# A change to a kernel

A Trainium2 kernel in raw Bass. Each change is traced through the code before it is run; then its result is given, and at the end why.

## The inputs

From the reference program:

~~~python
kernel_name = 'mk_metaformer_d1_conv_nchw256_2f6f80'
~~~

The reference program's inputs, by name, type and shape:

~~~text
x: float32 [16, 256, 32, 32]
L0_conv_codebook: float32 [2048, 256]
L0_ffn_W_gat: float32 [256, 16]
L0_ffn_att_src: float32 [4, 4]
L0_ffn_att_dst: float32 [4, 4]
L0_ffn_b_gat: float32 [16]
L0_ffn_ln_gamma: float32 [16]
L0_ffn_ln_beta: float32 [16]
L0_ffn_W1: float32 [4, 256, 512]
L0_ffn_b1: float32 [4, 512]
L0_ffn_W2: float32 [4, 512, 256]
L0_ffn_b2: float32 [4, 256]
L0_ffn_edge_index: int32 [2, 1048576]
~~~

## The kernel

This version passes the check below. Parts that the changes do not touch are left out, as marked.

~~~python
from contextlib import ExitStack
import concourse.bass as bass
from concourse import mybir
ALU = mybir.AluOpType
ACT = mybir.ActivationFunctionType
AX = mybir.AxisListType
F32 = mybir.dt.float32
BF16 = mybir.dt.bfloat16
F32R = mybir.dt.float32r
I32 = mybir.dt.int32
U32 = mybir.dt.uint32
RMAX = bass.bass_isa.ReduceOp.max
P = 128
BANK = 512
BIG = 2.0 ** 100
SPREAD = 60.0
PASSES = [(0, 0), (0, 1), (1, 0)]
NODE_BITS = 14
LOW_BITS = 7
CHUNK = 256
COUNTED = 88
TRUE = 40
GROUPS = 8
PLACES = 104
BATCH = 13
HOT = 8
KEYS = 10
V_PREP = 8 + 2 * (COUNTED + TRUE) // 8 - 2 + 9
ROUNDS_C = [(0, 3), (3, 6), (6, 9), (9, 11)]
HOT_AT = [(0, 3), (3, 6), (6, 9), (9, 11)]
BY_ACT = [1, 4, 7]
V_EXT = 1 + 2 * BATCH - 1 + 6
EXT_AT = [(0, 1)] + [(2 * q - 1, 2 * q + 1) for q in range(1, 7)] + [(13, 13)]
GROUP_LEAST = 2.0 ** -67
GATES = 44
class Tile:
    def __init__(self, j, r, unroll):
        self.j, self.r, self.unroll = j, r, unroll
    def back(self, n):
        return Tile(self.j, self.r - n, self.unroll)
    def slot(self, n):
        return self.r % n
    def n(self, per=1, plus=0):
        return self.j * (self.unroll * per) + (self.r * per + plus)
    def dmas(self, n, each=16):
        return self.j * (each * self.unroll // n) + each * (self.r // n + 1)
def held(eng, sem, value):
    eng.wait_ge(sem, value)
    eng.nop(nofuse=True)
def steps(eng, tiles, depth, step, unroll=4):
    first = -(-depth // unroll) * unroll
    for s in range(first):
        step(Tile(0, s, unroll), lambda k, s=s: 0 <= s - k < tiles)
    with eng.Fori(first // unroll, tiles // unroll) as j:
        for r in range(unroll):
            step(Tile(j, r, unroll), lambda k: True)
    for s in range(tiles, tiles + depth):
        step(Tile(tiles // unroll, s - tiles, unroll), lambda k, s=s: 0 <= s - k < tiles)
def metaformer(nc, x, cbT, cb, wgat, att, b_gat, gamma, beta, w1, b1, w2, b2, edges, out):
    M, D = x.shape
    NC = D // P
    K = cb.shape[0]
    _, NE, F = w1.shape
    FC = F // P
    NF = NE * FC
    HE = wgat.shape[1]
    HEADS = HE // NE
    E = edges.shape[1]
    NT = M // P
    G = BANK // P
    NG = M // BANK
    ET = E // P
    QN = K // BANK
    ROW = HE + 2 * HEADS
    SUM = HE + HEADS
    ST = HE + 3 * HEADS
    CHUNKS = E // P // CHUNK
    assert M == 1 << NODE_BITS and CHUNKS * 4 == NT
    CODES = CHUNKS * TRUE
    HB = COUNTED // HOT
    HV = 2 * HB - len(BY_ACT)
    GB = NT // GROUPS
    SB = PLACES // BATCH
    NB = GROUPS * SB
    t_d = nc.dram_tensor("t_scratch", [M, D], F32, kind="Internal").ap()
    tnT_d = nc.dram_tensor("tnT_scratch", [P, NC, M], F32, kind="Internal").ap()
    row_d = nc.dram_tensor("node_rows", [M, ROW], F32, kind="Internal").ap()
    st_d = nc.dram_tensor("node_states", [M, ST], F32, kind="Internal").ap()
    with ExitStack() as ctx:
        placed = {}
        def sb(name, shape, dt=F32):
            placed[name] = -(-nc.sbuf_base // 32) * 32
            return ctx.enter_context(nc.sbuf_tensor(name, shape, dt))
        def split_sb(name, over, at, words, **shape):
            a = nc.alloc_sbuf_tensor_at(name, [P, words], F32R, offset=placed[over] + 4 * at)[:]
            return a.rearrange("p (" + " ".join(shape) + ") -> p " + " ".join(shape), **shape)
        def ps(name, shape):
            return ctx.enter_context(nc.psum_tensor(name, shape, F32))
        def sem(name):
            return ctx.enter_context(nc.semaphore(name))
# ... lines 101 to 111 left out
        w1_s = sb("w1_s", [P, NC, NE, F])
        w2_s = sb("w2_s", [P, NF, D])
# ... lines 114 to 117 left out
        nrm3 = sb("nrm3", [3, K], BF16)
        b23 = sb("b23", [3, NE * D], BF16)
# ... lines 120 to 122 left out
        sc = room[:, NC * K:(NC + 2) * K].rearrange("p (b k) -> p b k", b=2)
        room2 = sb("room2", [P, 2 * 4 * D + 6 * 2 * D])
        def carve(at, words, **shape):
            a = room2[:, at:at + words]
            return a.rearrange("p (" + " ".join(shape) + ") -> p " + " ".join(shape), **shape)
# ... lines 128 to 134 left out
        mx = sb("mx", [P, 2, 8])
        ix = sb("ix", [P, 2, 8], U32)
# ... lines 137 to 142 left out
        T = sb("T", [P, NT, ROW])
# ... lines 144 to 178 left out
        S = room[:, 2 * K:2 * K + NT * ST].rearrange("p (i k) -> p i k", k=ST)
# ... lines 180 to 193 left out
        n3, rest, b2f, part = hv[0:3, 0:K], hv[0:3, K:2 * K], hv[0:3, 2 * K:2 * K + NE * D], hv[0:3, 3 * K:4 * K].bitcast(BF16)
# ... lines 195 to 204 left out
        banks = [ps(f"bank{i}", [P, BANK]) for i in range(8)]
# ... lines 206 to 209 left out
        wgt_ready msg_ready outer_ready sum_ps sum_ready e_chain m_chain m_exp""".split()
        s = {n: sem(n) for n in names}
        x_ld = [sem(f"x_ld{i}") for i in range(4)]
        zq_ld = [sem(f"zq_ld{i}") for i in range(2)]
        t_st = [sem(f"t_st{i}") for i in range(2)]
        tnT_st = [sem(f"tnT_st{i}") for i in range(2)]
        row_st = [sem(f"row_st{i}") for i in range(2)]
        ends_ld = sem("ends_ld")
        rows_ld = [sem(f"rows_ld{i}") for i in range(4)]
        tnG_ld = sem("tnG_ld")
        w1_ld, cb_hi_done, cb_lo_done, z_lo, ad_split, hot_sq, hot_asq, hot_act = (sem(n) for n in ("w1_ld", "cb_hi_done", "cb_lo_done", "z_lo", "ad_split", "hot_sq", "hot_asq", "hot_act"))
        tG_ld = [sem(f"tG_ld{i}") for i in range(2)]
        out_st = [sem(f"out_st{i}") for i in range(2)]
        g_chain, g_exp, g_sq = sem("g_chain"), sem("g_exp"), sem("g_sq")
        w_hi, w_lo, tn_hi, tn_lo, w_ps, gelu_out, h_hi, h_lo, y_ps, acc_done = (sem(n) for n in
            ("w_hi", "w_lo", "tn_hi", "tn_lo", "w_ps", "gelu_out", "h_hi", "h_lo", "y_ps", "acc_done"))
        GENERAL = general_path(nc, room, sem, banks, row_d, st_d, edges, ident, M, ROW, ST, HE, HEADS, ET, T, S, sums)
        T_v = T[:].rearrange("p i k -> p (i k)")
        adst_v = [a.rearrange("p i h -> p (i h)") for a in adst_p]
        ALL_T = 16 * NT // 2
        def by_act(h):
            return sum(b <= h for b in BY_ACT)
        def group_of(unit):
            return Tile(unit.j, unit.r // NE, unit.unroll // NE)
        block = ctx.enter_context(nc.Block())
        @block.sync
        def _(sp):
            sp.dma_start(cbT_s, cbT.rearrange("(c p) k -> p c k", p=P)).then_inc(s["wld"], 16)
            sp.dma_start(wg_s[:, :, 0:HE], wgat.rearrange("(c p) h -> p c h", p=P)).then_inc(s["wld"], 16)
            sp.dma_start(att_s[:], att.rearrange("(o a) h -> o a h", o=1).broadcast_to([P, 2, HE])).then_inc(s["wld"], 16)
            for k, v in enumerate((b_gat, gamma, beta)):
                sp.dma_start(gbb[:, k, :], v.rearrange("(o h) -> o h", o=1).broadcast_to([P, HE])).then_inc(s["wld"], 16)
            sp.dma_start(b2f, b2.rearrange("(o e) d -> o (e d)", o=1).broadcast_to([3, NE * D])).then_inc(s["wld"], 16)
            sp.dma_start(b1_s[:], b1).then_inc(s["wld"], 16)
            sp.dma_start(w2_s[:], w2.rearrange("e (c p) d -> p (e c) d", p=P)).then_inc(s["wld"], 16)
            edges_v = edges.rearrange("a (p e) -> p a e", p=P)
            def step(i, live):
                if live(0):
                    if live(4):
                        held(sp, s["t_ready"], i.back(4).n(1, 1))
                    sp.dma_start(xt[:, i.slot(4), :], x[bass.ds(i.n(P), P), :]).then_inc(x_ld[i.slot(4)], 16)
                    if i.r == 0:
                        if live(4):
                            held(sp, s["prep"], (i.j - 1) * V_PREP + KEYS)
                        sp.dma_start(ends[:], edges_v[:, :, bass.ds(i.j * CHUNK, CHUNK)]).then_inc(ends_ld, 16)
                if live(3):
                    k = i.back(3)
                    held(sp, s["t_ready"], k.n(1, 1))
                    sp.dma_start(t_d[bass.ds(k.n(P), P), :], tt[:, k.slot(2), :]).then_inc(t_st[k.slot(2)], 16)
                    held(sp, s["tnT_ready"], k.n(1, 1))
                    sp.dma_start(tnT_d[:, :, bass.ds(k.n(P), P)], tnT[:, k.slot(2), :, :]).then_inc(tnT_st[k.slot(2)], 16)
                    held(sp, s["h_evac"], k.n(1, 1))
                    sp.dma_start(row_d[bass.ds(k.n(P), P), :], T_v[:, bass.ds(k.n(ROW), ROW)]).then_inc(row_st[k.slot(2)], 16)
            steps(sp, NT, 3, step)
            sp.wait_ge(s["sc_ready"], NT * QN)
            sp.dma_start(w1_s[:], w1.rearrange("(c p) e f -> p c e f", p=P)).then_inc(w1_ld, 16)
            for q in t_st + tnT_st + row_st:
                sp.wait_ge(q, ALL_T)
            sp.dma_start(lastn[:], row_d[M - 1:M, :].broadcast_to([P, ROW])).then_inc(s["last_ld"], 16)
            sp.wait_ge(s["flag_ready"], 1)
            bad = sp.value_load(flag_i[0:1, 0:1], min_val=0, max_val=1)
            with sp.If(bad > 0):
                GENERAL.sync(sp)
            def unit(i, live):
                if live(0) and i.r % NE == 0:
                    g = group_of(i)
                    if live(NE):
                        held(sp, tn_lo, g.n(1, 0))
                    sp.dma_start(tnG, tnT_d[:, :, bass.ds(g.n(BANK), BANK)]).then_inc(tnG_ld, 16)
                    if live(2 * NE):
                        held(sp, acc_done, g.back(2).n(NE * G, G))
                    elif not live(1):
                        sp.wait_ge(g_chain, GATES)
                    sp.dma_start(tG[:, g.slot(2), :, :], t_d[bass.ds(g.n(BANK), BANK), :].rearrange("(k p) d -> p k d", p=P)).then_inc(tG_ld[g.slot(2)], 16)
                if live(3) and (i.r - 3) % NE == NE - 1:
                    g = group_of(i.back(3))
                    held(sp, acc_done, g.n(NE * G, NE * G))
                    sp.dma_start(out[bass.ds(g.n(BANK), BANK), :].rearrange("(k p) d -> p k d", p=P), acc[:, g.slot(2), :, :]).then_inc(out_st[g.slot(2)], 16)
            steps(sp, NG * NE, 3, unit, unroll=2 * NE)
            for q in out_st:
                sp.wait_ge(q, 16 * NG // 2)
        @block.gpsimd
        def _(pool):
# ... lines 293 to 307 left out
            pool.wait_ge(s["nrm_sq"], NC)
            pool.wait_ge(cb_hi_done, 1)
            pool.tensor_tensor(cb_p[1], cbT_s, cb_p[0].bitcast(F32), ALU.subtract).then_inc(cb_lo_done, 1)
            def step(i, live):
                if live(1):
                    k = i.back(1)
                    b = k.slot(2)
                    held(pool, s["ix_ready"], k.n(1, 1))
                    if live(3):
                        held(pool, s["z_diff"], k.back(2).n(1, 1))
                    pool.indirect_dma_start(out=zq[:, b, :], out_offset=None, in_=cb,
                                            in_offset=bass.IndirectOffsetOnAxis(ap=ix[:, b, 0:1], axis=0),
                                            bounds_check=K - 1, oob_is_err=False).then_inc(zq_ld[b], 16)
                    held(pool, zq_ld[b], k.dmas(2))
                    if live(3):
                        held(pool, s["z_st"], k.back(2).n(1, 1))
                    pool.tensor_tensor(zd[:, b, :], zq[:, b, :], xn[:, k.slot(4), :], ALU.subtract).then_inc(s["z_diff"], 1)
                    held(pool, s["z_diff"], k.n(1, 1))
                    if live(3):
                        held(pool, s["t_ready"], k.back(2).n(1, 1))
                    pool.tensor_tensor(zs[:, b, :], xn[:, k.slot(4), :], zd[:, b, :], ALU.add).then_inc(s["z_st"], 1)
                    held(pool, s["z_st"], k.n(1, 1))
                    if live(3):
                        held(pool, t_st[b], k.back(2).dmas(2))
                        held(pool, s["tn_ready"], k.back(2).n(1, 1))
                    pool.tensor_tensor(tt[:, b, :], xt[:, k.slot(4), :], zs[:, b, :], ALU.add).then_inc(s["t_ready"], 1)
# ... lines 334 to 338 left out
            def batch(i, live):
                if live(0):
                    if i.r % SB == 0:
                        held(pool, s["extract"], i.j * (2 * V_EXT) + ((i.r // SB + 1) * V_EXT + 1))
                    if live(4):
                        held(pool, s["msg_ready"], i.back(4).n(1, 1))
                    g = i.r // SB % 2
                    for t in range(BATCH):
                        c = i.r % SB * BATCH + t
                        pool.indirect_dma_start(out=rows[:, i.slot(4), t, :], out_offset=None, in_=row_d,
                                                in_offset=bass.IndirectOffsetOnAxis(ap=src_i[:, g, c:c + 1].bitcast(U32), axis=0),
                                                bounds_check=M - 1, oob_is_err=False).then_inc(rows_ld[i.slot(4)], 16)
# ... lines 351 to 357 left out
            pool.wait_ge(w_hi, 1)
            pool.tensor_tensor(w1_p[1], w1_s[:], w1_p[0].bitcast(F32), ALU.subtract).then_inc(w_lo, 1)
            pool.wait_ge(w_hi, 2)
            pool.tensor_tensor(w2_p[1], w2_s[:], w2_p[0].bitcast(F32), ALU.subtract).then_inc(w_lo, 1)
        @block.scalar
        def _(act):
            act.wait_ge(s["wld"], 16 * 9)
            for c in range(NC):
                act.activation(sc[:, c, :], cbT_s[:, c, :], ACT.Square).then_inc(s["nrm_sq"], 1)
            act.activation(cb_p[0], cbT_s, ACT.Copy).then_inc(cb_hi_done, 1)
            def low_rows(j, h):
                n = j * len(BY_ACT) + by_act(h)
                act.wait_ge(s["prep"], j * V_PREP + (V_PREP + 2))
                if h >= 2:
                    act.wait_ge(s["hot_used"], j * HB + (h - 1))
                elif not (isinstance(j, int) and j == 0):
                    act.wait_ge(s["hot_used"], j * HB + (h - 1))
                for t in range(HOT):
                    ins = act.activation(hotA[:, h % 2, :, t], iota[:], ACT.Square, bias=low_n[:, h * HOT + t:h * HOT + t + 1])
                ins.then_inc(hot_asq, 1)
                act.wait_ge(hot_asq, n)
                act.activation(hotA[:, h % 2, :, :], hotA[:, h % 2, :, :], ACT.Relu, bias=one_c[:], scale=-1.0).then_inc(hot_act, 1)
            def step(i, live):
                if live(0):
                    act.wait_ge(s["d_mv"], i.n(1, 1))
                    if live(2):
                        act.wait_ge(s["d_rstd"], i.back(2).n(1, 1))
                    act.activation(std[:, i.slot(2):i.slot(2) + 1], mv[:, i.slot(2), 1:2], ACT.Sqrt, bias=eps_c[:]).then_inc(s["a_std"], 1)
                if live(0):
                    b = i.slot(2)
                    act.wait_ge(s["pzT"], i.n(1, 1))
                    if live(2):
                        act.wait_ge(s["sc_ready"], i.back(2).n(QN, QN))
                    act.activation(zT[:, b, 0, :, :], banks[4][:, 0:D].rearrange("p (c t) -> p c t", c=NC), ACT.Copy).then_inc(s["zT_ready"], 1)
                k = i.back(2)
                if live(2):
                    b2_ = k.slot(2)
                    act.wait_ge(s["d_mv2"], k.n(1, 1))
                    if live(4):
                        act.wait_ge(s["d_rstd2"], k.back(2).n(1, 1))
                    act.activation(std2[:, b2_:b2_ + 1], mv2[:, b2_, 1:2], ACT.Sqrt, bias=eps_t[:]).then_inc(s["a_std2"], 1)
                def tn_evac():
                    act.wait_ge(s["ptT"], k.n(1, 1))
                    if live(4):
                        act.wait_ge(tnT_st[k.slot(2)], k.back(2).dmas(2))
                        act.wait_ge(s["h_ps"], k.back(2).n(1, 1))
                    act.activation(tnT[:, k.slot(2), :, :], banks[5][:, 0:D].rearrange("p (c t) -> p c t", c=NC), ACT.Copy).then_inc(s["tnT_ready"], 1)
                def row_evac():
                    act.wait_ge(s["h_ps"], k.n(1, 1))
                    act.activation(T_v[:, bass.ds(k.n(ROW), ROW)], banks[6][:, 0:ROW], ACT.Copy).then_inc(s["h_evac"], 1)
                if live(0):
                    for q in range(QN):
                        act.wait_ge(s["sc_ready"], i.n(QN, q + 1))
                        if live(2) and q == 0:
                            act.wait_ge(s["ix_ready"], i.back(2).n(1, 1))
                        act.activation(sc[:, b, q * BANK:(q + 1) * BANK], banks[q][:], ACT.Copy).then_inc(s["sc_evac"], 1)
                        if q == 0 and live(4) and HOT_AT[i.r][0] + 1 in BY_ACT:
                            low_rows(i.j - 1, HOT_AT[i.r][0] + 1)
                        if q == 1 and live(2):
                            tn_evac()
                        if q == 2 and live(2):
                            row_evac()
                elif live(2):
                    tn_evac()
                    row_evac()
# ... lines 423 to 428 left out
            def batch(i, live):
# ... lines 430 to 438 left out
                if live(0):
# ... lines 440 to 444 left out
                    for t in range(BATCH):
                        ins = act.activation(hotl[i.slot(4)][:, t, :], iota[:], ACT.Square, bias=lowg[:, g, c + t:c + t + 1])
                    ins.then_inc(hot_sq, 1)
                if live(2):
                    k = i.back(2)
# ... lines 450 to 454 left out
                if live(0):
                    act.wait_ge(hot_sq, i.n(1, 1))
                    act.activation(hotl[i.slot(4)], hotl[i.slot(4)], ACT.Relu, bias=one_c[:], scale=-1.0).then_inc(s["hot_l"], 1)
            steps(act, NB, 4, batch, unroll=2 * SB)
            act.wait_ge(s["m_exp"], 1)
            act.activation(tE[:], tE[:], ACT.Exp).then_inc(s["m_exp"], 1)
            act.activation(rk[:], rk[:], ACT.Exp).then_inc(s["m_exp"], 1)
            act.wait_ge(s["flag_ready"], 1)
            bad = act.value_load(flag_i[0:1, 0:1], min_val=0, max_val=1)
            with act.If(bad > 0):
                GENERAL.scalar(act)
            act.wait_ge(w1_ld, 16)
            act.activation(w1_p[0], w1_s[:], ACT.Copy).then_inc(w_hi, 1)
            act.wait_ge(g_chain, 1)
            act.activation(w2_p[0], w2_s[:], ACT.Copy).then_inc(w_hi, 1)
            act.wait_ge(g_sq, 1)
            act.activation(g2[:], g1[:], ACT.Sqrt, bias=eps_t[:]).then_inc(g_sq, 1)
            act.wait_ge(g_exp, 1)
# ... lines 473 to 494 left out
        def _(pe):
            pe.wait_ge(s["nrm_sq"], NC)
            pe.wait_ge(s["const"], 12)
            for q in range(QN):
                for c in range(NC):
                    mm = pe.matmul(banks[q][0:3, :], halves[:], sc[:, c, q * BANK:(q + 1) * BANK], start=c == 0, stop=c == NC - 1)
            mm.then_inc(s["nrm_ps"], 1)
            pe.wait_ge(s["n_chain"], QN + 2 * 9)
            pe.wait_ge(s["prep"], 2)
            pe.wait_ge(cb_lo_done, 1)
            pe.wait_ge(s["fold"], 2 * NC)
            pe.matmul(banks[7][:, 0:NT], zero_b[:], zero_b[:], start=True, stop=False, skip_group_check=True)
            def counts(j, first, last):
                for h in range(first, last):
                    pe.wait_ge(s["hot_ready"], j * HV + (2 * (h + 1) - by_act(h)))
                    if h in BY_ACT:
                        pe.wait_ge(hot_act, j * len(BY_ACT) + by_act(h))
                    for t in range(HOT):
                        mm = pe.matmul(banks[7][:, 0:NT], hotA[:, h % 2, :, t], hotB[:, h % 2, :, t], start=False, stop=False, skip_group_check=True)
                    mm.then_inc(s["hot_used"], 1)
            def step(i, live):
                if live(0):
                    pe.wait_ge(s["xn_ready"], i.n(1, 1))
                    if live(1):
                        pe.wait_ge(z_lo, i.back(1).n(1, 1))
                    for c in range(NC):
                        mm = pe.transpose(banks[4][:, c * P:(c + 1) * P], xn[:, i.slot(4), c * P:(c + 1) * P], ident[:])
                    mm.then_inc(s["pzT"], 1)
                k = i.back(2)
                def tn_transposed():
                    pe.wait_ge(s["tn_ready"], k.n(1, 1))
                    if live(3):
                        pe.wait_ge(s["tnT_ready"], k.back(1).n(1, 1))
                    for c in range(NC):
                        mm = pe.transpose(banks[5][:, c * P:(c + 1) * P], tn[:, k.slot(2), c * P:(c + 1) * P], ident[:])
                    mm.then_inc(s["ptT"], 1)
                def node_row():
                    pe.wait_ge(s["tnT_ready"], k.n(1, 1))
                    if live(3):
                        pe.wait_ge(s["h_evac"], k.back(1).n(1, 1))
                    for c in range(NC):
                        mm = pe.matmul(banks[6][:, 0:ROW], tnT[:, k.slot(2), c, :], wg_s[:, c, :], start=c == 0, stop=c == NC - 1)
                    mm.then_inc(s["h_ps"], 1)
                if live(0):
                    h0, h1 = HOT_AT[i.r] if live(4) else (0, 0)
                    pe.wait_ge(s["zT_ready"], i.n(1, 1))
                    for q in range(QN):
                        if q == 2:
                            counts(i.j - 1, h0, min(h0 + 1, h1))
                            if live(2):
                                tn_transposed()
                        if live(1):
                            pe.wait_ge(s["sc_evac"], i.back(1).n(QN, q + 1))
                        if q == 3 and live(2):
                            node_row()
                        cols = slice(q * BANK, (q + 1) * BANK)
                        pe.matmul(banks[q][:], ones3[:], nrm3[:, cols], start=True, stop=False)
                        for a, b in PASSES:
                            if q == 0 and a == 1:
                                pe.wait_ge(z_lo, i.n(1, 1))
                            for c in range(NC):
                                mm = pe.matmul(banks[q][:], zT[:, i.slot(2), a, c, :], cb_p[b][:, c, cols], start=False, stop=(a, c) == (1, NC - 1))
                        mm.then_inc(s["sc_ready"], 1)
                    counts(i.j - 1, min(h0 + 1, h1), h1)
                elif live(2):
                    tn_transposed()
                    node_row()
            steps(pe, NT, 3, step)
            counts(CHUNKS - 1, 0, HB)
            pe.matmul(banks[7][:, 0:NT], zero_b[:], zero_b[:], start=False, stop=True, skip_group_check=True).then_inc(s["cnt_ps"], 1)
            pe.wait_ge(ad_split, 2)
            def batch(i, live):
                if live(1):
# ... lines 568 to 639 left out
        def _(v):
            def split(dst, src, n, chain, at):
                for k in range(3):
                    v.tensor_copy(part[:, 0:n], rest[:, 0:n] if k else src).then_inc(chain, 1)
                    at += 1
                    v.wait_ge(chain, at)
                    if k == 0:
                        v.tensor_scalar(dst[:], part[:, 0:n], sel3[:, 0:1], None, ALU.mult).then_inc(chain, 1)
                    else:
                        v.scalar_tensor_tensor(out=dst[:], in0=part[:, 0:n], scalar=sel3[:, k:k + 1], in1=dst[:], op0=ALU.mult, op1=ALU.add).then_inc(chain, 1)
                    v.tensor_tensor(rest[:, 0:n], rest[:, 0:n] if k else src, part[:, 0:n], ALU.subtract).then_inc(chain, 1)
                    at += 2
                    v.wait_ge(chain, at)
                return at
            v.memset(over[:], 0.0).then_inc(s["prep"], 1)
            v.memset(zero_b[:], 0.0).then_inc(s["prep"], 1)
            v.wait_ge(s["nrm_ps"], 1)
            for q in range(QN):
                v.tensor_copy(n3[:, q * BANK:(q + 1) * BANK], banks[q][0:3, :]).then_inc(s["n_chain"], 1)
            v.wait_ge(s["n_chain"], QN)
            v.wait_ge(s["const"], 12)
            v.tensor_scalar(xor_i[:], xor_i[:], 2 * NODE_BITS - 3, None, ALU.logical_shift_left).then_inc(s["extract"], 1)
            at = split(nrm3, n3, K, s["n_chain"], QN)
            v.wait_ge(s["wld"], 16 * 9)
            for c in range(NC):
                v.tensor_tensor(prod[:, c, :, :], wg_s[:, c, 0:HE].unsqueeze(1).broadcast_to([P, 2, HE]), att_s[:], ALU.mult).then_inc(s["fold"], 1)
            v.wait_ge(s["fold"], NC)
            for c in range(NC):
                v.tensor_reduce(wg_s[:, c, HE:], prod[:, c, :, :].rearrange("p a (h e) -> p (a h) e", h=HEADS), AX.X, ALU.add).then_inc(s["fold"], 1)
            split(b23, b2f, NE * D, s["n_chain"], at)
            class Prep:
                def __init__(self):
                    self.n = 2
                def did(self, j, ins):
                    ins.then_inc(s["prep"], 1)
                    self.n += 1
                    return self.n
                def wait(self, j, n):
                    held(v, s["prep"], j * V_PREP + n)
            prep = Prep()
            done = {}
            def sort_out(j, r, h0, h1):
                n = [2 * h0]
                def between():
                    if n[0] < 2 * h1:
                        one_hot(j - 1, n[0] // 2, n[0] % 2)
                        n[0] += 1
                if r == 0:
                    prep.n = 2
                    held(v, ends_ld, j * 16 + 16)
                    src, dst = ends[:, 0, :], ends[:, 1, :]
                    prep.did(j, v.tensor_tensor(any_i[:], src, dst, ALU.bitwise_or))
                    n1 = prep.did(j, v.tensor_scalar(code_i[:], dst, NODE_BITS, 1 << 2 * NODE_BITS, ALU.logical_shift_left, ALU.bitwise_or))
                    prep.did(j, v.tensor_scalar(gone[:], src, float(M), None, ALU.is_ge))
                    n2 = prep.did(j, v.tensor_scalar(keyc[:], dst, 1.0, None, ALU.add))
                    prep.wait(j, n1)
                    n3_ = prep.did(j, v.tensor_tensor(code_i[:], code_i[:], src, ALU.bitwise_or))
                    prep.wait(j, n2)
                    n4 = prep.did(j, v.tensor_tensor(keyc[:], keyc[:], gone[:], ALU.mult))
                    prep.wait(j, n3_)
                    done["t"] = prep.did(j, v.scalar_tensor_tensor(out=keyt[:], in0=any_i[:], scalar=float(M), in1=code_i[:].bitcast(F32), op0=ALU.is_lt, op1=ALU.mult))
                    prep.wait(j, n4)
                    done["c"] = prep.did(j, v.scalar_tensor_tensor(out=keyc[:], in0=dst, scalar=float(M), in1=keyc[:], op0=ALU.is_lt, op1=ALU.mult))
                    assert prep.n == KEYS
                for k in range(*ROUNDS_C[r]):
                    prep.wait(j, done["c"])
                    done["c"] = prep.did(j, v.max(gotc[:, 8 * k:8 * k + 8], keyc[:]))
                    if k < TRUE // 8:
                        prep.wait(j, done["t"])
                        done["t"] = prep.did(j, v.max(gott[:, 8 * k:8 * k + 8], keyt[:]))
                    else:
                        between()
                    if k < COUNTED // 8 - 1:
                        prep.wait(j, done["c"])
                        done["c"] = prep.did(j, v.match_replace(keyc[:], gotc[:, 8 * k:8 * k + 8], keyc[:], 0.0))
                    if k < TRUE // 8 - 1:
                        prep.wait(j, done["t"])
                        done["t"] = prep.did(j, v.match_replace(keyt[:], gott[:, 8 * k:8 * k + 8], keyt[:], 0.0))
                    else:
                        between()
                while n[0] < 2 * h1:
                    between()
            def finish(j):
# ... lines 723 to 737 left out
                prep.wait(j, n)
            def one_hot(j, h, half):
                if half == 0 and h in BY_ACT:
                    return
                if half == 0 or h in BY_ACT:
                    if h >= 2:
                        held(v, s["hot_used"], j * HB + (h - 1))
                    elif not (isinstance(j, int) and j == 0):
                        held(v, s["hot_used"], j * HB)
                dst, bits = ((hotA, low), (hotB, blk))[half]
                v.tensor_tensor(dst[:, h % 2, :, :], iotab[:], bits[:, h * HOT:(h + 1) * HOT].unsqueeze(1).broadcast_to([P, P, HOT]), ALU.is_equal).then_inc(s["hot_ready"], 1)
            def one_hots(j, first, last):
                for h in range(first, last):
                    one_hot(j, h, 0)
                    one_hot(j, h, 1)
            def step(i, live):
                k2 = i.back(2)
                c = k2.slot(2)
                h0, h1 = HOT_AT[i.r] if live(0) and live(4) else (0, 0)
                b = i.slot(2)
                if live(0):
                    held(v, x_ld[i.slot(4)], i.dmas(4))
                    v.bn_stats(stat[:, b, :], xt[:, i.slot(4), :]).then_inc(s["d_stat"], 1)
                if h1:
                    one_hot(i.j - 1, h0, 0)
                if live(0):
                    held(v, s["d_stat"], i.n(1, 1))
                    if live(2):
                        held(v, s["xn_ready"], i.back(2).n(1, 1))
                        held(v, s["a_std"], i.back(2).n(1, 1))
                    v.bn_aggr(mv[:, b, :], stat[:, b, :]).then_inc(s["d_mv"], 1)
                if h1:
                    one_hot(i.j - 1, h0, 1)
                if live(2):
                    held(v, s["t_ready"], k2.n(1, 1))
                    v.bn_stats(stat2[:, c, :], tt[:, c, :]).then_inc(s["d_stat2"], 1)
                if live(0):
                    held(v, s["a_std"], i.n(1, 1))
                    v.reciprocal(rstd[:, b:b + 1], std[:, b:b + 1]).then_inc(s["d_rstd"], 1)
                    held(v, s["d_rstd"], i.n(1, 1))
                    v.tensor_scalar(xn[:, i.slot(4), :], xt[:, i.slot(4), :], mv[:, b, 0:1], rstd[:, b:b + 1], ALU.subtract, ALU.mult).then_inc(s["xn_ready"], 1)
                if live(2):
                    held(v, s["d_stat2"], k2.n(1, 1))
                    if live(4):
                        held(v, s["tn_ready"], k2.back(2).n(1, 1))
                    v.bn_aggr(mv2[:, c, :], stat2[:, c, :]).then_inc(s["d_mv2"], 1)
                if live(1):
                    k = i.back(1)
                    held(v, s["sc_evac"], k.n(QN, QN))
                    v.max(mx[:, k.slot(2), :], sc[:, k.slot(2), :]).then_inc(s["d_mx"], 1)
                if live(0):
                    held(v, s["zT_ready"], i.n(1, 1))
                    v.tensor_tensor(zT[:, b, 1, :, :], banks[4][:, 0:D].rearrange("p (c t) -> p c t", c=NC), zT[:, b, 0, :, :].bitcast(F32), ALU.subtract).then_inc(z_lo, 1)
                if live(2):
                    held(v, s["a_std2"], k2.n(1, 1))
                    v.reciprocal(rstd2[:, c:c + 1], std2[:, c:c + 1]).then_inc(s["d_rstd2"], 1)
                if live(1):
                    k = i.back(1)
                    held(v, s["d_mx"], k.n(1, 1))
                    if live(3):
                        held(v, zq_ld[k.slot(2)], k.back(2).dmas(2))
                    v.max_index(ix[:, k.slot(2), :], mx[:, k.slot(2), :], sc[:, k.slot(2), :]).then_inc(s["ix_ready"], 1)
                if live(2):
                    held(v, s["d_rstd2"], k2.n(1, 1))
                    if live(4):
                        held(v, s["ptT"], k2.back(2).n(1, 1))
                    v.tensor_scalar(tn[:, c, :], tt[:, c, :], mv2[:, c, 0:1], rstd2[:, c:c + 1], ALU.subtract, ALU.mult).then_inc(s["tn_ready"], 1)
                if live(0):
                    sort_out(i.j, i.r, h0 + 1, h1)
                if live(0) and i.r == 3:
                    finish(i.j)
            steps(v, NT, 3, step)
            v.wait_ge(s["h_evac"], NT)
            v.tensor_reduce(gm[:, 0, :], T[:, :, HE:SUM].rearrange("p i h -> p h i"), AX.X, ALU.max).then_inc(s["node"], 1)
            v.tensor_reduce(gm[:, 2, :], T[:, :, HE:SUM].rearrange("p i h -> p h i"), AX.X, ALU.min).then_inc(s["node"], 1)
            v.wait_ge(s["node"], 2)
            v.tensor_scalar(gm[:, 1, :], gm[:, 2, :], -1.0, None, ALU.mult).then_inc(s["node"], 1)
            v.tensor_copy(adst[:], T[:, :, SUM:ROW]).then_inc(s["node"], 1)
            v.tensor_copy(adst_p[0], T[:, :, SUM:ROW]).then_inc(ad_split, 1)
            v.wait_ge(ad_split, 1)
            v.tensor_tensor(adst_p[1], T[:, :, SUM:ROW], adst_p[0].bitcast(F32), ALU.subtract).then_inc(ad_split, 1)
            one_hots(CHUNKS - 1, 0, HB)
            class Extract:
                def did(self, g, ins):
                    ins.then_inc(s["extract"], 1)
                    self.n += 1
                def wait(self, g):
                    held(v, s["extract"], g[0] * (2 * V_EXT) + (g[1] * V_EXT + 1 + self.n))
            ex = Extract()
            def extract(g, q, half):
                if q == 0 and half == 0:
                    ex.n = 0
                    ex.wait(g)
                    ex.did(g, v.tensor_scalar(left.bitcast(I32), codes.bitcast(I32), xor_i[:, bass.ds(g[0] * 2 + g[1], 1)], None, ALU.bitwise_xor))
                a, b = EXT_AT[q]
                mid = (a + b + 1) // 2
                for k in range(a, mid) if half == 0 else range(mid, b):
                    ex.wait(g)
                    ex.did(g, v.max(gotg[:, 8 * k:8 * k + 8], left))
                    if k < BATCH - 1:
                        ex.wait(g)
                        ex.did(g, v.match_replace(left, gotg[:, 8 * k:8 * k + 8], left, 0.0))
                if q == SB - 1 and half == 1:
                    p = g[1] % 2
                    got = gotg[:].bitcast(I32)
                    ex.wait(g)
                    ex.did(g, v.tensor_tensor(over[:, 2:3], over[:, 2:3], gotg[:, PLACES - 1:PLACES], ALU.max))
                    ex.did(g, v.tensor_scalar(part_i[:, 0, :], got, NODE_BITS, P - 1, ALU.logical_shift_right, ALU.bitwise_and))
                    ex.did(g, v.tensor_scalar(part_i[:, 1, :], got, NODE_BITS + LOW_BITS, None, ALU.logical_shift_right))
                    ex.did(g, v.tensor_scalar(src_i[:, p, :], got, M - 1, None, ALU.bitwise_and))
                    ex.wait(g)
                    ex.did(g, v.tensor_scalar(lowg[:, p, :], part_i[:, 0, :], -1.0, None, ALU.mult))
                    ex.did(g, v.tensor_scalar(blkg[:, p, :], part_i[:, 1, :], float(2 * NT - GB), None, ALU.subtract))
                    assert ex.n == V_EXT, ex.n
            for q in range(SB):
                extract((0, 0), q, 0)
                extract((0, 0), q, 1)
            v.wait_ge(s["cnt_ps"], 1)
            v.tensor_copy(cnt[:], banks[7][:, 0:NT]).then_inc(s["node"], 1)
            v.wait_ge(s["node_max"], 1)
            for q in t_st + tnT_st:
                v.wait_ge(q, ALL_T)
            sums_v = sums[:].rearrange("p i k -> p (i k)")
            def batch(i, live):
# ... lines 862 to 884 left out
                if live(2):
# ... lines 886 to 893 left out
                    held(v, s["e_chain"], k.n(5, 2))
                    v.scalar_tensor_tensor(out=ea[:, 3:5, :, :], in0=ea[:, 1:3, :, :], scalar=0.2, in1=ea[:, 1:3, :, :], op0=ALU.mult, op1=ALU.max).then_inc(s["e_chain"], 1)
                    held(v, s["e_chain"], k.n(5, 3))
                    v.tensor_tensor(ea[:, 0, :, :], ea[:, 3, :, :], ea[:, 4, :, :], ALU.subtract).then_inc(s["e_chain"], 1)
                    held(v, s["e_chain"], k.n(5, 4))
                    if live(3):
                        held(v, s["wgt_ready"], k.n(1, 0))
                    v.tensor_scalar(ea[:, 5, :, :], ea[:, 0, :, :], 0.0, None, ALU.min).then_inc(s["scores"], 1)
                if live(0):
                    extract(nxt, q, 1)
# ... lines 904 to 920 left out
            def mlink(ins):
                ins.then_inc(s["m_chain"], 1)
                m[0] += 1
                v.wait_ge(s["m_chain"], m[0])
            def over_nodes(a):
                return a.unsqueeze(1).broadcast_to([P, NT, a.shape[1]])
            def by_head(a):
                return a.rearrange("p i (h e) -> p i h e", h=HEADS)
            def leaky(out_, in_):
                return v.scalar_tensor_tensor(out=out_, in0=in_, scalar=0.2, in1=in_, op0=ALU.mult, op1=ALU.max)
# ... lines 931 to 943 left out
            mlink(v.tensor_scalar(over[:, 3:4], flag[:, 2:3], SPREAD, None, ALU.is_gt))
            v.tensor_reduce(flag[:, 0:1], over[:], AX.X, ALU.max).then_inc(s["zone"], 1)
            v.wait_ge(s["m_exp"], 3)
            mlink(v.tensor_tensor(rk[:], rk[:], cnt[:].unsqueeze(2).broadcast_to([P, NT, HEADS]), ALU.mult))
# ... lines 948 to 961 left out
            def link(ins):
                ins.then_inc(g_chain, 1)
                c[0] += 1
                v.wait_ge(g_chain, c[0])
            def bc(a, n):
                return a.unsqueeze(2).broadcast_to([P, NT, n])
            def over_tiles(k):
                return gbb[:, k, :].unsqueeze(1).broadcast_to([P, NT, HE])
# ... lines 970 to 1028 left out
class general_path:
    def __init__(self, nc, room, sem, banks, row_d, st_d, edges, ident, M, ROW, ST, HE, HEADS, ET, T, S, sums):
        self.banks, self.row_d, self.st_d, self.edges, self.ident = banks, row_d, st_d, edges, ident
        self.M, self.ROW, self.ST, self.HE, self.HEADS, self.ET = M, ROW, ST, HE, HEADS, ET
        self.T, self.S, self.sums = T, S, sums
        at = [0]
        def sb(_, shape, dt=F32):
            n = 1
            for d in shape[1:]:
                n *= d
            a = room[:, at[0]:at[0] + n]
            at[0] += n
            if dt != F32:
                a = a.bitcast(dt)
            if len(shape) == 3:
                a = a.rearrange("p (a b) -> p a b", a=shape[1])
            return a
        self.lower = sb("lower", [P, P])
        self.ends = sb("ends", [P, 2], I32)
        self.isrc = sb("isrc", [P, 1], U32)
        self.idst = sb("idst", [P, 1], U32)
        self.iwr = sb("iwr", [P, 1], U32)
        self.dstf = sb("dstf", [P, 1])
        self.rs = sb("rs", [P, ROW])
        self.so = sb("so", [P, ST])
        self.sn = sb("sn", [P, ST])
        self.ee = sb("ee", [P, 2, HEADS])
        self.eq = sb("eq", [P, P])
        self.pen = sb("pen", [P, P])
        self.msk = sb("msk", [P, HEADS, P])
        self.tm = sb("tm", [P, HEADS])
        self.df = sb("df", [P, 2, HEADS])
        self.ex = sb("ex", [P, 2, HEADS])
        self.vv = sb("vv", [P, HE + HEADS])
        self.oc = sb("oc", [P, HE + HEADS])
        self.cnt = sb("cnt", [P, 1])
        self.s = {n: sem("gp_" + n) for n in "init stored st_ld ld eq_ps eT_ps v sum_ps exp".split()}
        self.PARTS = 4
        self.dma = [{n: sem(f"gp_{n}{k}") for n in ("rows", "states", "wr")} for k in range(self.PARTS)]
    V = 21
    def sync(self, sp):
        s = self.s
        states = self.st_d.rearrange("(i p) k -> p i k", p=P)
        sp.wait_ge(s["init"], 8)
        sp.dma_start(states, self.S).then_inc(s["stored"], 16)
        with sp.Fori(0, self.ET) as i:
            for k in range(2):
                sp.dma_start(self.ends[:, k:k + 1], self.edges[k, bass.ds(i * P, P)].rearrange("(p o) -> p o", o=1)).then_inc(s["ld"], 16)
            held(sp, s["v"], i * self.V + 3)
        for part in self.dma:
            sp.wait_ge(part["wr"], 16 * self.ET // self.PARTS)
        sp.dma_start(self.S, states).then_inc(s["st_ld"], 16)
    def gpsimd(self, pool):
# ... lines 1082 to 1086 left out
        at = bass.IndirectOffsetOnAxis
        N = self.ET // self.PARTS
# ... lines 1089 to 1100 left out
    def scalar(self, act):
        s = self.s
        with act.Fori(0, self.ET) as i:
            act.wait_ge(s["v"], i * self.V + 12)
            act.activation(self.ex[:], self.df[:], ACT.Exp).then_inc(s["exp"], 1)
    def tensor(self, pe):
        s, b, H = self.s, self.banks, self.HEADS
        with pe.Fori(0, self.ET) as i:
            pe.wait_ge(s["v"], i * self.V + 3)
            pe.matmul(b[0][:, 0:P], self.dstf[:].broadcast_to([P, P]), self.ident[:], start=True, stop=True).then_inc(s["eq_ps"], 1)
            pe.wait_ge(s["v"], i * self.V + 5)
            for h in range(H):
                mm = pe.matmul(b[1][:, h * P:(h + 1) * P], self.ee[:, 1, h:h + 1].broadcast_to([P, P]), self.ident[:], start=True, stop=True)
            mm.then_inc(s["eT_ps"], 1)
            pe.wait_ge(s["v"], i * self.V + 14)
            pe.matmul(b[2][:, 0:self.HE + H], self.eq[:], self.vv[:], start=True, stop=True).then_inc(s["sum_ps"], 1)
    def vector(self, v):
        s, b, H, HE, M = self.s, self.banks, self.HEADS, self.HE, self.M
        NE = HE // H
        T, S = self.T, self.S
# ... lines 1121 to 1127 left out
        v.wait_ge(s["init"], 7)
        v.scalar_tensor_tensor(out=S[:, :, HE + H:HE + 2 * H], in0=self.sums[:, :, 0:H], scalar=0.2, in1=self.sums[:, :, 0:H], op0=ALU.mult, op1=ALU.max).then_inc(s["init"], 1)
        v.wait_ge(s["init"], 9)
        rs, so, sn, ee, eq, pen, msk = self.rs, self.so, self.sn, self.ee, self.eq, self.pen, self.msk
        N = self.ET // self.PARTS
# ... lines 1133 to 1136 left out
            def do(ins, wait=True):
                ins.then_inc(s["v"], 1)
                c[0] += 1
                if wait:
                    held(v, s["v"], i * self.V + c[0])
# ... lines 1142 to 1174 left out
_INS = ["x", "cbT", "cb", "wgat", "att", "b_gat", "gamma", "beta", "w1", "b1", "w2", "b2", "edges"]
def kernel(x, L0_conv_codebook, L0_ffn_W_gat, L0_ffn_att_src, L0_ffn_att_dst, L0_ffn_b_gat, L0_ffn_ln_gamma,
# ... lines 1177 to 1180 left out
    B, C, H, W = x.shape
# ... lines 1182 to 1197 left out
    aps = [nc.dram_tensor(n, arrays[n].shape, mybir.dt.from_np(arrays[n].dtype), kind="ExternalInput").ap() for n in _INS]
    out = nc.dram_tensor("out", (B * H * W, C), mybir.dt.float32, kind="ExternalOutput").ap()
# ... lines 1200 to 1204 left out
~~~

## The check

Each version is built for the chip and then run in the instruction-level simulator with its race detector on. The run must end, and the outputs must be finite and agree with the reference within bounds. A version can fail by a data race, a semaphore race, a deadlock, NaN or inf, wrong values, a read of memory that it has not written, or a refusal by the build. The simulator fills memory that was never written with NaN and refuses most reads of bytes that still belong to an earlier tile.

## Change 1, to the kernel above

~~~diff
--- before.py
+++ after.py
@@ -28,7 +28,7 @@
 V_PREP = 8 + 2 * (COUNTED + TRUE) // 8 - 2 + 9
 ROUNDS_C = [(0, 3), (3, 6), (6, 9), (9, 11)]
 HOT_AT = [(0, 3), (3, 6), (6, 9), (9, 11)]
-BY_ACT = [1, 4, 7]
+BY_ACT = [0, 3, 6]
 V_EXT = 1 + 2 * BATCH - 1 + 6
 EXT_AT = [(0, 1)] + [(2 * q - 1, 2 * q + 1) for q in range(1, 7)] + [(13, 13)]
 GROUP_LEAST = 2.0 ** -67
@@ -217,7 +217,7 @@
         ends_ld = sem("ends_ld")
         rows_ld = [sem(f"rows_ld{i}") for i in range(4)]
         tnG_ld = sem("tnG_ld")
-        w1_ld, cb_hi_done, cb_lo_done, z_lo, ad_split, hot_sq, hot_asq, hot_act = (sem(n) for n in ("w1_ld", "cb_hi_done", "cb_lo_done", "z_lo", "ad_split", "hot_sq", "hot_asq", "hot_act"))
+        w_ld, cb_hi_done, cb_lo_done, z_lo, ad_split, hot_sq, hot_asq, hot_act = (sem(n) for n in ("w_ld", "cb_hi_done", "cb_lo_done", "z_lo", "ad_split", "hot_sq", "hot_asq", "hot_act"))
         tG_ld = [sem(f"tG_ld{i}") for i in range(2)]
         out_st = [sem(f"out_st{i}") for i in range(2)]
         g_chain, g_exp, g_sq = sem("g_chain"), sem("g_exp"), sem("g_sq")
@@ -241,7 +241,6 @@
                 sp.dma_start(gbb[:, k, :], v.rearrange("(o h) -> o h", o=1).broadcast_to([P, HE])).then_inc(s["wld"], 16)
             sp.dma_start(b2f, b2.rearrange("(o e) d -> o (e d)", o=1).broadcast_to([3, NE * D])).then_inc(s["wld"], 16)
             sp.dma_start(b1_s[:], b1).then_inc(s["wld"], 16)
-            sp.dma_start(w2_s[:], w2.rearrange("e (c p) d -> p (e c) d", p=P)).then_inc(s["wld"], 16)
             edges_v = edges.rearrange("a (p e) -> p a e", p=P)
             def step(i, live):
                 if live(0):
@@ -262,7 +261,8 @@
                     sp.dma_start(row_d[bass.ds(k.n(P), P), :], T_v[:, bass.ds(k.n(ROW), ROW)]).then_inc(row_st[k.slot(2)], 16)
             steps(sp, NT, 3, step)
             sp.wait_ge(s["sc_ready"], NT * QN)
-            sp.dma_start(w1_s[:], w1.rearrange("(c p) e f -> p c e f", p=P)).then_inc(w1_ld, 16)
+            sp.dma_start(w1_s[:], w1.rearrange("(c p) e f -> p c e f", p=P)).then_inc(w_ld, 16)
+            sp.dma_start(w2_s[:], w2.rearrange("e (c p) d -> p (e c) d", p=P)).then_inc(w_ld, 16)
             for q in t_st + tnT_st + row_st:
                 sp.wait_ge(q, ALL_T)
             sp.dma_start(lastn[:], row_d[M - 1:M, :].broadcast_to([P, ROW])).then_inc(s["last_ld"], 16)
@@ -361,7 +361,7 @@
             pool.tensor_tensor(w2_p[1], w2_s[:], w2_p[0].bitcast(F32), ALU.subtract).then_inc(w_lo, 1)
         @block.scalar
         def _(act):
-            act.wait_ge(s["wld"], 16 * 9)
+            act.wait_ge(s["wld"], 16 * 8)
             for c in range(NC):
                 act.activation(sc[:, c, :], cbT_s[:, c, :], ACT.Square).then_inc(s["nrm_sq"], 1)
             act.activation(cb_p[0], cbT_s, ACT.Copy).then_inc(cb_hi_done, 1)
@@ -463,7 +463,7 @@
             bad = act.value_load(flag_i[0:1, 0:1], min_val=0, max_val=1)
             with act.If(bad > 0):
                 GENERAL.scalar(act)
-            act.wait_ge(w1_ld, 16)
+            act.wait_ge(w_ld, 32)
             act.activation(w1_p[0], w1_s[:], ACT.Copy).then_inc(w_hi, 1)
             act.wait_ge(g_chain, 1)
             act.activation(w2_p[0], w2_s[:], ACT.Copy).then_inc(w_hi, 1)
@@ -653,20 +653,20 @@
                 return at
             v.memset(over[:], 0.0).then_inc(s["prep"], 1)
             v.memset(zero_b[:], 0.0).then_inc(s["prep"], 1)
-            v.wait_ge(s["nrm_ps"], 1)
-            for q in range(QN):
-                v.tensor_copy(n3[:, q * BANK:(q + 1) * BANK], banks[q][0:3, :]).then_inc(s["n_chain"], 1)
-            v.wait_ge(s["n_chain"], QN)
             v.wait_ge(s["const"], 12)
             v.tensor_scalar(xor_i[:], xor_i[:], 2 * NODE_BITS - 3, None, ALU.logical_shift_left).then_inc(s["extract"], 1)
-            at = split(nrm3, n3, K, s["n_chain"], QN)
-            v.wait_ge(s["wld"], 16 * 9)
+            v.wait_ge(s["wld"], 16 * 8)
             for c in range(NC):
                 v.tensor_tensor(prod[:, c, :, :], wg_s[:, c, 0:HE].unsqueeze(1).broadcast_to([P, 2, HE]), att_s[:], ALU.mult).then_inc(s["fold"], 1)
             v.wait_ge(s["fold"], NC)
             for c in range(NC):
                 v.tensor_reduce(wg_s[:, c, HE:], prod[:, c, :, :].rearrange("p a (h e) -> p (a h) e", h=HEADS), AX.X, ALU.add).then_inc(s["fold"], 1)
-            split(b23, b2f, NE * D, s["n_chain"], at)
+            at = split(b23, b2f, NE * D, s["n_chain"], 0)
+            v.wait_ge(s["nrm_ps"], 1)
+            for q in range(QN):
+                v.tensor_copy(n3[:, q * BANK:(q + 1) * BANK], banks[q][0:3, :]).then_inc(s["n_chain"], 1)
+            v.wait_ge(s["n_chain"], at + QN)
+            split(nrm3, n3, K, s["n_chain"], at + QN)
             class Prep:
                 def __init__(self):
                     self.n = 2
@@ -816,7 +816,6 @@
             v.tensor_copy(adst_p[0], T[:, :, SUM:ROW]).then_inc(ad_split, 1)
             v.wait_ge(ad_split, 1)
             v.tensor_tensor(adst_p[1], T[:, :, SUM:ROW], adst_p[0].bitcast(F32), ALU.subtract).then_inc(ad_split, 1)
-            one_hots(CHUNKS - 1, 0, HB)
             class Extract:
                 def did(self, g, ins):
                     ins.then_inc(s["extract"], 1)
@@ -850,7 +849,9 @@
                     ex.did(g, v.tensor_scalar(blkg[:, p, :], part_i[:, 1, :], float(2 * NT - GB), None, ALU.subtract))
                     assert ex.n == V_EXT, ex.n
             for q in range(SB):
+                one_hots(CHUNKS - 1, 2 * q, min(2 * q + 1, HB))
                 extract((0, 0), q, 0)
+                one_hots(CHUNKS - 1, min(2 * q + 1, HB), min(2 * q + 2, HB))
                 extract((0, 0), q, 1)
             v.wait_ge(s["cnt_ps"], 1)
             v.tensor_copy(cnt[:], banks[7][:, 0:NT]).then_inc(s["node"], 1)
~~~

### Trace

1. The hunks, in order.
 - `BY_ACT` goes from `[1, 4, 7]` to `[0, 3, 6]`. It touches `by_act`, `low_rows`, `one_hot`, `counts`, `HV`, `hot_act`, `hot_ready`, `hotA`.
 - Semaphore `w1_ld` becomes `w_ld`.
 - The `w2_s` load leaves the prologue. It now follows the `w1_s` load and increments `w_ld`.
 - The scalar queue's wait on `wld` falls from 16 * 9 to 16 * 8.
 - The scalar queue waits for `w_ld` 32 instead of `w1_ld` 16.
 - In the vector prologue the `wld` wait becomes 16 * 8, the `b23` split moves ahead of the `n3` copies and the `nrm3` split, and the `n_chain` offsets change (`n3`, `rest`, `part`, banks 0 to QN-1).
 - `one_hots(CHUNKS - 1, 0, HB)` is removed as a block and spread through the loop over `extract((0, 0), q, ...)`.

2. Constants. `M == 1 << NODE_BITS` gives 16384 nodes, so NT = 128 and CHUNKS = 32. HB = 88 // 8 = 11. HV = 22 - 3 = 19, unchanged because the list still holds three entries. With the new list `by_act(0)` = 1, `by_act(2)` = 1, `by_act(3)` = 2, `by_act(6)` = 3, `by_act(10)` = 3.

3. `BY_ACT`, vector side. `one_hot` does `if half == 0 and h in BY_ACT: return`, so for h = 0, 3, 6 the vector queue writes only `hotB`, and the low rows in `hotA` must come from the scalar queue. Per chunk it increments `hot_ready` 22 - 3 = 19 times, which agrees with HV. For h = 0 the tensor queue waits for j * 19 + 2 - 1 = j * 19 + 1, exactly the single `hotB` write. For h = 1 it waits for 4 - 1 = 3, which covers `hotB` of 0 and both halves of 1. These counts fit.

4. `BY_ACT`, scalar side. Who now writes the low rows of h = 0, 3, 6? Within `step` the only printed call is under `if q == 0 and live(4) and HOT_AT[i.r][0] + 1 in BY_ACT:`. `HOT_AT` is `[(0, 3), (3, 6), (6, 9), (9, 11)]`, so the tested value is 1 for r = 0, 4 for r = 1, 7 for r = 2 and 10 for r = 3. With the old list the first three were members. With `[0, 3, 6]` none of the four is. This condition is Python evaluated while the kernel is built, and the diff does not alter it, so the Fori body carries no `low_rows` from this place. Lines 423 to 428 are left out, so step 6 tests whether anything there could help.

5. Tensor side of the same rows. `steps` with depth 3 and unroll 4 gives first = 4. Tiles 0 to 3 are peeled off with `live(4)` false, so h0, h1 = 0, 0 there and no counts are made. The Fori then starts at j = 1. At r = 0, h0, h1 = 0, 3, and at q == 2 the code calls `counts(i.j - 1, h0, min(h0 + 1, h1))`, that is chunk 0, h = 0 to 1. Since `h in BY_ACT`, it issues `pe.wait_ge(hot_act, j * len(BY_ACT) + by_act(h))`, which is `hot_act` >= 0 * 3 + 1 = 1. The only printed increment of `hot_act` is the Relu at the end of `low_rows`.

6. Can the scalar queue reach any later call that would raise `hot_act`? At tile 4 the scalar queue runs its q loop with `act.wait_ge(s["sc_ready"], i.n(QN, q + 1))`. The tensor queue stops before the matmuls of q = 2 in tile 4, so `sc_ready` stays at 4 * QN + 2. The scalar queue evacuates banks 0 and 1, does `tn_evac` after q = 1 if `ptT` permits, and then waits for 4 * QN + 3. `tn_transposed` itself follows `counts` in the tensor queue, so `ptT` for tile 2 is not raised either, and the scalar queue already stops in `tn_evac`. Whatever lines 423 to 428 hold behind the call of `steps` comes after this point in the scalar queue's stream. Nothing there can be reached first, so the cycle closes: the tensor queue waits for `hot_act`, and the scalar queue waits for a tensor-queue increment.

7. Could the wait be met by something stale? `hot_act` is created fresh by `sem` and no printed line other than `low_rows` touches it. The peeled tiles have `live(4)` false and cannot call `low_rows`. The value stays 0. The other queues then starve: the vector queue needs `sc_evac` of tile 4 for tile 5, and the sync queue needs later `t_ready`.

8. A second consequence of h = 0 in the list, for any call of `low_rows` with h = 0 and a later chunk: it waits for `hot_used` >= j * 11 - 1, while `hotA` slot 0 was last read by h = 10 of the chunk before, which is signalled at j * 11. That wait is one short for a reuse of the slot. No such call executes before the stop of step 6, so it ranks behind.

9. `w_ld`. Both loads add 16 and the scalar queue waits for 32, the full total. The Trainium skill's page on DMA warns that two transfers in flight on one semaphore make an intermediate value meaningless. Here only the complete sum is used, so the sharing does no harm. The pool queue's reads of `w1_s` and `w2_s` follow `w_hi` 1 and 2, both behind that wait.

10. `wld`. The remaining prologue loads are `cbT_s`, `wg_s`, `att_s`, three into `gbb`, `b2f` and `b1_s`: eight, or 128. Both printed waits ask for 16 * 8. The pool queue's lines 293 to 307 are left out and may hold waits of their own.

11. The split order. The `b23` split raises `n_chain` from 0 to 9 and returns 9; each wait in it equals the count so far. The copies add QN, then the wait is for 9 + QN, then the second split ends at QN + 18. The tensor queue waits for `QN + 2 * 9`, the same total. `b2f` is loaded by the sync queue and covered by the `wld` wait. `n3` occupies 0 to K of `hv`, apart from `rest`, `part` and `b2f`, and `rest` and `part` are rewritten only after the last wait of the first split. The reordering is sound.

12. The interleaved `one_hots`. For q = 0 to 5 the pairs cover h = 0 and 1 up to 10 alone; for q = 6 and 7 the ranges are empty. All 11 are made once, in order. `extract` waits only on `extract`, and both sets sit on one queue, so the interleaving adds no cycle of its own.

13. Weighing. The loads, the split order and the interleaving hold. The list `[0, 3, 6]` does not match the site that tests `HOT_AT[i.r][0] + 1`, so no low rows are made and `hot_act` stays 0 when the tensor queue asks for 1 in the first Fori trip. This happens on every schedule and comes before the short slot wait of step 8. The forecast is a hang.

Verdict before the run: it deadlocks (chance of passing: 3 in 100).

### Result

The version deadlocked.

~~~text
DeadlockException: Deadlock detected!
simulate(): machine quiescent with 21 timeline(s) still parked — deadlock:
  Core 0: ACT waits for PE, PE waits for ACT.
  The program has branches, so an instruction said to be still to come may never run.
  Core 0: ACT is stuck at I-12727 (FusedRegOps, just before kernel.py:404): ptT (Sem124) is 2 and must be >= 3. PE I-4272 (Matmult, kernel.py:529) would add 1, but comes 11 instructions after I-4257, where PE is stuck; 5 more instructions would add to it.
  Core 0: PE is stuck at I-425
~~~

## Trying a fix

Steps 4 to 6 found it: ACT waits in `tn_evac` for `ptT` 3 against 2, and PE I-4272 lies behind I-4257, likely the `hot_act` wait; the message is cut there. The `low_rows` site must follow `BY_ACT`, and step 8's short slot wait needs mending too.

~~~diff
--- before.py
+++ after.py
@@ -372,5 +372,5 @@
                     act.wait_ge(s["hot_used"], j * HB + (h - 1))
                 elif not (isinstance(j, int) and j == 0):
-                    act.wait_ge(s["hot_used"], j * HB + (h - 1))
+                    act.wait_ge(s["hot_used"], j * HB)
                 for t in range(HOT):
                     ins = act.activation(hotA[:, h % 2, :, t], iota[:], ACT.Square, bias=low_n[:, h * HOT + t:h * HOT + t + 1])
@@ -412,6 +412,6 @@
                             act.wait_ge(s["ix_ready"], i.back(2).n(1, 1))
                         act.activation(sc[:, b, q * BANK:(q + 1) * BANK], banks[q][:], ACT.Copy).then_inc(s["sc_evac"], 1)
-                        if q == 0 and live(4) and HOT_AT[i.r][0] + 1 in BY_ACT:
-                            low_rows(i.j - 1, HOT_AT[i.r][0] + 1)
+                        if q == 0 and live(4) and HOT_AT[i.r][0] in BY_ACT:
+                            low_rows(i.j - 1, HOT_AT[i.r][0])
                         if q == 1 and live(2):
                             tn_evac()
~~~

The scalar queue makes rows 0, 3 and 6 after evacuating bank 0, before PE asks for them at q == 2. Their `hot_used` waits need only counts from earlier tiles, so no cycle returns, and row 0 now waits for row 10 of the chunk before. The last chunk's calls likely sit in lines 423 to 428 and may name old rows; the interleaved `extract` may also meet memory placed in left-out lines. Both seem less likely than a pass. Chance of passing: 82 in 100.

The patched version passed the check.

The pass confirms that the retargeted `low_rows` site cures the hang with the whole change kept; nothing ran on a chip. The second edit was not tested alone. On the slot reuse of step 8: in the loop, tile 4j's first `sc_ready` already follows row 10's count in PE order. The edit states that order locally and gives up none there. The forecast guessed at lines 423 to 428.

## Why change 1 failed

The rule comes from the code: each member of `BY_ACT` must be a row that a `low_rows` call makes in every chunk, at a point that the scalar queue can reach without the tensor queue's count of that row. In the first passing kernel, the + 1 in the test matched the list 1, 4, 7, which protected these lines. A chip would hang too (not run): the Trainium skill's page on hangs lists unsatisfiable semaphore waits as a cause.

The trace in hindsight. The forecast was right. Steps 4 to 6 decided it. Step 7 is false in "no printed line other than `low_rows` touches it": `counts` waits on `hot_act`; what holds is that no other printed line increments it. Its last sentence also misplaces the other stops: the vector queue already stops at the end of tile 4, where `one_hot` for h = 2 waits for `hot_used` 1, and the sync queue stops in tile 5 at `tnT_ready` 3, while the `t_ready` that it needs there is met. Step 6 handles the left-out lines by their place after the q loop. Step 8's wait, j * 11 - 1 against j * 11, is short by itself, but a loop call comes after `sc_ready` of its own tile, which the tensor queue raises after h = 10 of the chunk before. So the short wait left no race on the slot there; for the last chunk it depends on lines left out. The patched version keeps the load move, the split order and the interleaving, so its pass bears out steps 9, 11 and 12 together, for this check.

To carry over. When a list moves work from one queue to another, evaluate every membership test on it for each unrolled index, and check that each index skipped by the old writer has a producer whose increment can be reached without first passing the consumer's wait. Before calling a slot wait short, look for an earlier wait in the same queue that already gives the order.
